# A change to a kernel

A Trainium2 kernel in Tile for eight cores. Each change is traced through the code before it is run; then its result is given, and at the end why.

## The inputs

From the reference program:

~~~python
kernel_name = 'mk_macaron_d1_jaxref_r8_440fea'
~~~

The reference program's inputs, by name, type and shape, before any split over the cores:

~~~text
L0_attn_x: bfloat16 [8, 256, 256]
L0_attn_Wq: bfloat16 [256, 256]
L0_attn_bq: bfloat16 [256]
L0_attn_Wk: bfloat16 [64, 256]
L0_attn_bk: bfloat16 [64]
L0_attn_Wv: bfloat16 [64, 256]
L0_attn_bv: bfloat16 [64]
L0_attn_Wo: bfloat16 [256, 256]
L0_attn_bo: bfloat16 [256]
L0_attn_q_gain: bfloat16 [16]
L0_ffn_router_w: bfloat16 [8, 256]
L0_ffn_gate_w: bfloat16 [8, 512, 256]
L0_ffn_up_w: bfloat16 [8, 512, 256]
L0_ffn_down_w: bfloat16 [8, 256, 512]
~~~

## The kernel

This version passes the check below. Parts that the changes do not touch are left out, as marked.

~~~python
import numpy as np
import concourse.bass as bass
import concourse.tile as tile
from concourse import mybir
from concourse.masks import make_identity
BF = mybir.dt.bfloat16
F32 = mybir.dt.float32
I32 = mybir.dt.int32
ALU = mybir.AluOpType
ACT = mybir.ActivationFunctionType
AX = mybir.AxisListType
NE, I, H, S = 8, 512, 256, 256
NH, NKV, HD = 16, 4, 16
NC = 4
NS = 120
LN_EPS = 1e-5
RMS_EPS = 1.1920929e-07
TOP_P = 0.9
GAIN_SAFE = 8.0
EXP_SET, SILU_SET = "natural_log_exp_and_others", "silu_and_others"
def input_shard_spec():
    all8 = ("core_a", "core_b", "hbm")
    return {
        "L0_attn_x": (all8, None, None),
        "L0_ffn_gate_w": (all8, None, None),
        "L0_ffn_up_w": (all8, None, None),
        "L0_ffn_down_w": (all8, None, None),
    }
def _rope_table():
    inv = 1.0 / 10000.0 ** (np.arange(0, HD, 2, dtype=np.float32) / HD)
    fr = np.outer(np.arange(S, dtype=np.float32), inv).astype(np.float32)
    c, s = np.cos(fr), np.sin(fr)
    return np.concatenate([c, c, s, -s], axis=1).astype(np.float32)
def _tie_table():
    t = np.zeros((128, NE, NE), np.float32)
    for e in range(NE):
        t[:, e, :e] = -1e-38
    return t.reshape(128, NE * NE)
class Buf:
    def __init__(self, plan, make, tag=None):
        self.plan, self.make, self.tag = plan, make, tag
        self._t = None
        self.writers, self.readers, self.users = [], [], 0
        self.held = False
        self.bank = None
    @property
    def t(self):
        if self._t is None:
            self._t = self.make()
        return self._t
    def __getitem__(self, k):
        return self.t[k]
class View:
    def __init__(self, buf, part):
        self.buf, self.part = buf, part
    def __getitem__(self, k):
        return self.part(self.buf[:])[k]
class Op:
    __slots__ = ("eng", "dur", "fn", "alts", "deps", "bufs", "prio", "seq", "end", "start", "bl", "ndep", "kids", "ready", "name", "extra")
LAT = {"PE": 0.20, "ACT": 0.16, "DVE": 0.17, "POOL": 0.12, "DMA": 0.0, "SEND": 0.0, "REG": 0.0}
ORDER = ("DMA", "SEND", "REG", "PE", "DVE", "ACT", "POOL")
HOLD = 0.6
SLACK = 0.25
class Plan:
    def __init__(self, slots):
        self.ops, self.slots, self.prio, self.extra, self.slow = [], slots, 0, 0.0, 1.0
    def buf(self, make, tag=None, psum=False):
        b = Buf(self, make, tag)
        if psum:
            b.bank = ("", -1.0)
        return b
    def op(self, eng, dur, fn, r=(), w=(), after=(), hold=(), name="", extra=0.0):
        o = Op()
        o.alts = dict(zip(eng, dur)) if isinstance(eng, (list, tuple)) else None
        o.eng, o.dur = (eng[0], dur[0]) if o.alts else (eng, dur * self.slow if eng == "PE" else dur)
        o.fn, o.prio, o.seq, o.name, o.extra = fn, self.prio, len(self.ops), name, extra or self.extra
        deps = {id(a): a for a in after}
        for b in r:
            for p in b.writers:
                deps[id(p)] = p
        for b in w:
            for p in b.readers:
                deps[id(p)] = p
        o.deps = list(deps.values())
        o.bufs = list({id(b): b for b in (*r, *w, *hold)}.values())
        for b in o.bufs:
            b.users += 1
        for b in r:
            b.readers.append(o)
        for b in w:
            if b.readers:
                b.readers, b.writers = [], []
            b.writers.append(o)
        o.end = None
        self.ops.append(o)
        return o
    def run(self, warm=None, since=0.0, warm2=None, first=None, late={}, pace=0.11):
# ... lines 98 to 111 left out
        def enter(o):
            for e in o.alts or (o.eng,):
                pool[e].append(o)
# ... lines 115 to 118 left out
        while done < len(self.ops):
# ... lines 120 to 123 left out
            for e in ORDER:
# ... lines 125 to 127 left out
                for o in pool[e]:
                    if o.ready > t + 1e-9:
                        continue
                    if o.alts and e != o.eng and (avail[o.eng] <= t + 1e-9 and o.name in ("qT", "kT") or o.prio and o.name in ("qT", "kT") or t + o.alts[e] > max(avail[o.eng], t) + o.dur + SLACK):
                        continue
                    need = {}
# ... lines 134 to 138 left out
                    if any(b.bank and b.bank[0] != e and t + 1e-9 < b.bank[1] for b in o.bufs):
                        continue
                    if best is None or (o.prio, -o.bl, o.seq) < (best.prio, -best.bl, best.seq):
                        best = o
                if best is None:
                    continue
                o = best
                dur = o.alts[e] if o.alts else o.dur
                if any(h.prio < o.prio and t + 1e-9 < h.ready < t + HOLD * dur for h in pool[e]):
                    continue
                for q in o.alts or (e,):
# ... lines 150 to 177 left out
        if warm:
# ... lines 179 to 182 left out
            for o in order:
# ... lines 184 to 190 left out
                for k in range(int((o.start - a - margin) / pace)):
                    w = Op()
                    w.eng, w.alts, w.fn, w.start, w.end, w.name, w.prio = "PE", None, warm, a + pace * k, a + pace * k + 0.066, "warm", 0
                    fill.append(w)
                last = o.end
            order = sorted(order + fill, key=lambda o: o.start)
        self.order, self.ops = order, []
        for o in order:
            o.fn(o.eng) if o.alts else o.fn()
def pe(*cols):
    return sum(max(c, 8) * 0.000513 + 0.0015 for c in cols)
def dve(n, rate=1.0):
    return 0.063 + n / 960.0 / rate
def act(n):
    return 0.055 + n / 1200.0
def pl(n):
    return 0.1 + n * 0.0022
def kernel(tc, ins, outs):
# ... lines 209 to 215 left out
    V, A, G, T = nc.vector, nc.scalar, nc.gpsimd, nc.tensor
    P = Plan({"gu": 3, "at": 4, "sg": 6, "a": 6})
# ... lines 218 to 223 left out
    ):
        cnt = [0]
        def sb(name, shape, dt=F32):
            cnt[0] += 1
            n = f"{name}_{cnt[0]}"
            return P.buf(lambda: cp.tile(shape, dt, name=n))
        def at(name, shape, dt=F32):
            return P.buf(lambda: pa.tile(shape, dt, name=name, tag="at"), "at", True)
        def gu(name, shape, dt=F32):
            return P.buf(lambda: pg.tile(shape, dt, name=name, tag="gu"), "gu", True)
        def ff(name):
            return P.buf(lambda: fp.tile([128, 4, NS], BF, name=name, tag=name), name)
        op = P.op
        def copy(n, dst, src, r, w, name="", first="DVE", rate=2):
            eng = ("DVE", "ACT") if first == "DVE" else ("ACT", "DVE")
            cost = {"DVE": dve(n, rate), "ACT": act(n)}
            op(eng, [cost[e] for e in eng],
               lambda e: V.tensor_copy(out=dst(), in_=src()) if e == "DVE" else A.copy(out=dst(), in_=src()), r=r, w=w, name=name)
# ... lines 242 to 255 left out
        def load(eng, buf, dst, src, at_us):
            eng.dma_start(out=dst, in_=src)
            arrive.append((at_us, buf))
# ... lines 259 to 277 left out
        for us, buf in arrive:
            dma = op("DMA", us - last_at, lambda: None, w=[buf], after=[dma] if last_at else [])
            last_at = us
        tie = lambda: tab[:, 0:64].rearrange("p (a b) -> p a b", a=NE)
        rope = lambda: tab[:, 64:128].rearrange("p (t c) -> p t c", t=2)
        ident = sb("ident", [128, 128], BF)
        op("POOL", 1.6, lambda: make_identity(nc, ident[:]), w=[ident])
        upper = sb("upper", [128, 128], BF)
        slot = sb("slot", [128, NS, NE], BF)
        def f():
            G.memset(upper[:], 1.0)
            G.affine_select(out=upper[:], in_=upper[:], pattern=[[1, 128]], compare_op=ALU.is_gt, fill=0.0,
                            base=0, channel_multiplier=-1)
            G.iota(slot[:], pattern=[[1, NS], [0, NE]], base=1, channel_multiplier=0, allow_small_or_imprecise_dtypes=True)
        op("POOL", 2.2, f, w=[upper, slot], after=[])
        ones = sb("ones", [128, 128], BF)
        op("DVE", 0.15, lambda: V.memset(ones[:], 1.0), w=[ones])
        eps = sb("eps", [128, 1])
        op("DVE", 0.06, lambda: V.memset(eps[:], LN_EPS), w=[eps])
        act_set = [None]
        def use_set(name, after=()):
            act_set[0] = P.buf(None)
            return op("ACT", 1.3, lambda: A.preload_act_table_set(name), after=after, w=[act_set[0]], name="set")
        use_set(EXP_SET)
        mw = [sb(f"mw{c}", [128, 768], BF) for c in range(NC)]
        W = [cp.tile([128, NE, 768], BF, name=f"W{c}") for c in range(NC)]
        Wgu = [P.buf(None) for _ in range(NC)]
        Wd = [P.buf(None) for _ in range(NC)]
        every = [cp.tile([128, 8, H], BF, name=f"every{t}") for t in range(2)]
# ... lines 307 to 311 left out
        def send(dst, src, sem):
            inc = cc.remote_dma_broadcast_einops(dst, src, remote_sem=sem, repeat="R p f -> S p R f")
            waits.append((sem, inc, dst))
        def flush():
            for sem, inc, dst in waits:
                cc.wait_inc(sem, inc, acquire=[dst])
            waits.clear()
        sends = []
        def prep(c, lo, hi, sem, wbufs, us):
            tp = gu("tpw", [128, 6, 128], BF)
            for k in range(lo // 256, hi // 256):
                for hc in range(2):
# ... lines 324 to 326 left out
                    else:
                        b = wd_n
                        src = lambda hc=hc: wd_n[:, hc, c * 128:(c + 1) * 128]
                    op("PE", 0.107, lambda k=k, hc=hc, src=src: T.transpose(tp[:, 2 * k + hc, :], src(), ident[:]),
                       r=[b, ident], w=[tp], name=f"tpw{c}.{k}")
            n = hi - lo
            mwb = P.buf(None)
            copy(n, lambda: mw[c][:, lo:hi], lambda: tp[:, lo // 128:hi // 128, :].rearrange("p a b -> p (a b)"), [tp], [mwb], f"mw{c}",
                 "DVE" if c == 0 else "ACT")
            sends.append(op("POOL", 0.05, lambda: send(W[c][:, :, lo:hi], mw[c][:, lo:hi], sem), r=[mwb], after=sends[-1:], name="send"))
            o = op("SEND", us, lambda: None, after=sends[-1:], w=wbufs, name="arrive")
            return o
        op("SEND", 5.1, lambda: None)
        prep(0, 0, 512, cc.sems[NC + 2], [Wgu[0]], 3.5)
        prep(0, 512, 768, cc.sems[0], [Wd[0]], 1.46)
        for c in range(1, NC):
            if c < NC - 1:
                prep(c, 0, 768, cc.sems[c], [Wgu[c], Wd[c]], 4.4)
            else:
                prep(c, 0, 512, cc.sems[c], [Wgu[c]], 2.95)
                prep(c, 512, 768, cc.sems[NC + 3], [Wd[c]], 1.46)
        arr = op("POOL", 0.0, flush, after=sends, name="flush")
        W_ready = arr
        cmask = sb("cmask", [128, 4, 128], BF)
# ... lines 351 to 357 left out
        def memsets():
# ... lines 359 to 364 left out
            for t in range(2):
# ... lines 366 to 370 left out
                G.memset(sqb[t][:], 16.0 * RMS_EPS)
        op("POOL", 5.0, memsets, w=[cmask, cmaskT, *qpad, *kpad, *vaug, *sqb, *Pwpad], after=[arr], name="memsets")
        rwT = sb("rwT", [128, 2, 8])
        rwh, rwl = sb("rwh", [128, 2, 8], BF), sb("rwl", [128, 2, 8], BF)
        tpr = at("tpr", [128, 2, 8], BF)
        def f():
            for hc in range(2):
                T.transpose(tpr[:, hc, :], rwn[:, hc * 128:(hc + 1) * 128], ident[0:8, 0:8])
        op("PE", 0.13, f, r=[rwn, ident], w=[tpr], name="tpr")
        rwb = sb("rwb", [128, 2, 8], BF)
        op("DVE", dve(16), lambda: V.tensor_copy(out=rwb[:], in_=tpr[:]), r=[tpr], w=[rwb], name="rwb")
        srp = at("srp", [128, 8])
        def f():
            for hc in range(2):
                T.matmul(srp[:], lhsT=ones[:], rhs=rwb[:, hc, :], start=(hc == 0), stop=(hc == 1))
        op("PE", 0.06, f, r=[ones, rwb], w=[srp], name="srp")
        op("DVE", dve(16), lambda: V.scalar_tensor_tensor(out=rwT[:], in0=srp[:].unsqueeze(1).to_broadcast([128, 2, 8]), scalar=-1.0 / H,
                                                         in1=rwb[:], op0=ALU.mult, op1=ALU.add), r=[srp, rwb], w=[rwT], name="rwT")
        def split(n, src, hi, lo, r, w):
            op("DVE", dve(n), lambda: V.tensor_copy(out=hi(), in_=src()), r=r, w=w, name="split")
            op("DVE", dve(n), lambda: V.tensor_tensor(out=lo(), in0=src(), in1=hi(), op=ALU.subtract), r=r + w, w=w, name="split")
        split(16, lambda: rwT[:], lambda: rwh[:], lambda: rwl[:], [rwT], [rwh, rwl])
        def rsqrt(n, out_, src, srcv, bias=None):
            op("ACT", 0.1 + n / 1200, lambda: A.activation(out=out_[:], in_=srcv(), func=ACT.Ln, bias=bias[:] if bias else 0.0, scale=1.0),
               r=[src, act_set[0]] + ([bias] if bias else []), w=[out_], name="ln")
            op("ACT", 0.1 + n / 1200, lambda: A.activation(out=out_[:], in_=out_[:], func=ACT.Exp, scale=-0.5), r=[out_, act_set[0]], w=[out_], name="rs")
        xns = []
        def normalise(src, srcv, mv, mvv, rs, rsv):
            xn = sb("xn", [128, H], BF)
            xns.append(op("DVE", dve(256), lambda: V.tensor_scalar(out=xn[:], in0=srcv(), scalar1=mvv(), scalar2=rsv(),
                                                                   op0=ALU.subtract, op1=ALU.mult), r=[src, mv, rs], w=[xn], name="xn"))
            return xn
        def ln_transposed(src, srcv, t):
# ... lines 404 to 409 left out
            def f():
                for hc in range(2):
                    T.transpose(tp[:, hc, :], xn[:, hc * 128:(hc + 1) * 128], ident[:])
            op("PE", pe(128, 128), f, r=[xn, ident], w=[tp], name="tpx")
            xT = sb(f"xT{t}", [128, 2, 128], BF)
            copy(256, lambda: xT[:], lambda: tp[:], [tp], [xT], "xT", "ACT")
            return xT
        def router(lraw, lrawv, rs, n):
            lt, mx, pr, sm = sb("lt", [128, n, 8]), sb("rmx", [128, n]), sb("pe", [128, n, 8]), sb("sm", [128, n])
            op("DVE", dve(8 * n), lambda: V.tensor_copy(out=lt[:], in_=lrawv()), r=[lraw], w=[lt], name="lt")
            op("DVE", dve(8 * n), lambda: V.tensor_reduce(out=mx[:], in_=lt[:], axis=AX.X, op=ALU.max, negate=True), r=[lt], w=[mx], name="mx")
# ... lines 421 to 451 left out
                def g(t=t, w_=w_, kp=kp):
                    op("DVE", 0.08, lambda: V.scalar_tensor_tensor(out=kp[:], in0=ex[:, t], scalar=thr[:, t:t + 1], in1=pr[:, t],
                                                                  op0=ALU.is_le, op1=ALU.mult), r=[ex, thr, pr], w=[kp])
                    op("DVE", 0.08, lambda: V.tensor_scalar(out=w_[:], in0=kp[:], scalar1=rc[:, t:t + 1], scalar2=0.5,
                                                           op0=ALU.mult, op1=ALU.mult), r=[kp, rc], w=[w_])
# ... lines 457 to 460 left out
        PT = [sb(f"PT{t}", [NS, NE, 128], BF) for t in range(2)]
# ... lines 462 to 464 left out
        def positions(keep, t, prev):
            ps = at("pos", [128, NE])
            def f():
                T.matmul(ps[:], lhsT=upper[:], rhs=keep[:], start=True, stop=prev is None)
                if prev is not None:
                    T.matmul(ps[:], lhsT=ones[:], rhs=prev[:], start=False, stop=True)
            op("PE", 0.08, f, r=[upper, keep, ones] + ([prev] if prev is not None else []), w=[ps], name="pos")
            v = sb("v", [128, NE], BF)
            op("DVE", 0.08, lambda: V.scalar_tensor_tensor(out=v[:], in0=ps[:], scalar=1.0, in1=keep[:], op0=ALU.add, op1=ALU.mult),
               r=[ps, keep], w=[v], name="v")
            return v
        def overflow_flag(keep, unsafe=None):
            ps = at("cnt", [1, NE])
            def f():
                for t in range(2):
                    T.matmul(ps[:], lhsT=ones[:, 0:1], rhs=keep[t][:], start=(t == 0), stop=(t == 1))
            op("PE", 0.08, f, r=[ones, *keep], w=[ps], name="cnt")
            m, fl = sb("cmax", [1, 1]), sb("flag", [1, 1], I32)
            op("DVE", 0.08, lambda: V.tensor_reduce(out=m[:], in_=ps[:], axis=AX.X, op=ALU.max), r=[ps], w=[m])
            op("DVE", 0.08, lambda: V.tensor_scalar(out=fl[:], in0=m[:], scalar1=NS + 0.5, scalar2=unsafe[0:1, 0:1] if unsafe else None,
                                                           op0=ALU.is_gt, **({"op1": ALU.max} if unsafe else {})),
               r=[m] + ([unsafe] if unsafe else []), w=[fl])
            return fl
        def one_hot(v, t, behind=False):
            halves = [(0, 4), (4, 8)]
            for lo, hi in halves:
                P.prio = int(behind and lo > 0)
                op("DVE", dve(NS * (hi - lo), 2), lambda lo=lo, hi=hi: V.tensor_tensor(
                    out=Pt[t][:, :, lo:hi], in0=v[:, lo:hi].unsqueeze(1).to_broadcast([128, NS, hi - lo]), in1=slot[:, :, lo:hi], op=ALU.is_equal),
                    r=[v, slot], w=Pth[t][lo // 4:(hi + 3) // 4], name="P")
            P.prio = 0
        def gather_tokens(xn, first=()):
            gats, banks = [], [(at if k > (2 if first else 1) else gu)("xgp", [128, NS, 4]) for k in range(4)]
            begun = set()
            for t in range(2):
                for k, ps in enumerate(banks):
                    eh, hc = k // 2, k % 2
                    def f(t=t, eh=eh, hc=hc, ps=ps, k=k):
                        T.matmul(ps[:], lhsT=xn[t][:, hc * 128:(hc + 1) * 128], rhs=Pt[t][:, :, eh * 4:eh * 4 + 4],
                                 start=k not in begun, stop=k in begun)
                        begun.add(k)
                    gats.append(op("PE", pe(4 * NS), f, r=[xn[t], Pth[t][eh]], w=[ps], after=first, name="gat", extra=32.0 - k))
                    if t:
                        copy(512, lambda eh=eh, hc=hc: xg[eh][hc][:].rearrange("p e s -> p s e"), lambda ps=ps: ps[:], [ps], [xg[eh][hc]], "xg",
                             "ACT" if hc == 0 else "DVE", 1)
            return gats
        def weighted(wq, t, bank, extra=0.0, after=(), eng="DVE"):
            op(eng, dve(1024, 2) if eng == "DVE" else 2.4, lambda: (V if eng == "DVE" else G).tensor_tensor(
                out=Pw[t][:, 0:NS], in0=Pt[t][:], in1=wq[:].unsqueeze(1).to_broadcast([128, NS, NE]), op=ALU.mult), r=[*Pth[t], wq] + ([b for x in xg for b in x] if after else []), w=[Pw[t]], name="Pw")
            tp, prio = bank("tpP", [128, NE, 128], BF), P.prio
            if t:
                P.prio = 0
            def f():
                for e in range(NE):
                    T.transpose(tp[:, e, :], Pw[t][:, :, e], ident[:])
            op("PE", pe(*[128] * 8), f, r=[Pw[t], Pwpad[0], ident], w=[tp], after=after, name="tpP", extra=extra)
            P.extra, most = 5.0, P.extra
            for k in range(2):
                q = slice(4 * k, 4 * k + 4)
                copy(512, lambda q=q: PT[t][:, q], lambda q=q: tp[0:NS, q], [tp, *(b for x in xg for b in x)], [PT[t]], "PT", "ACT")
            P.prio, P.extra = prio, most
        class Experts:
            def __init__(self, tag, major, x=None):
                self.tag = tag
                self.accb = P.buf(lambda: pacc.tile([128, 2, 256], F32, name="acc" + tag, tag="acc"), psum=True)
                self.sgs = []
                self.y = {}
                self.count = [0] * NE
                self.first = True
                self.scattered = 0
                self.x, self.after = x, []
                for n, unit in enumerate(major):
                    self.unit(unit, n)
            def unit(self, unit, n):
# ... lines 539 to 544 left out
                def mm(dst, off):
                    for j, (e, c) in enumerate(unit):
                        for hc in range(2):
                            T.matmul(dst[:, j, :], lhsT=W[c][:, e, off + hc * 128:off + (hc + 1) * 128],
                                     rhs=xg[e // 4][hc][:, e % 4, :], start=(hc == 0), stop=(hc == 1))
                wr = [Wgu[c] for c in cs]
                go = op("PE", pe(*[NS] * 8), lambda: mm(g, 0), r=wr + src, w=[g], after=[W_ready], name="g", extra=rest + 2.5)
                self.sgs += [op("ACT", act(4 * NS), lambda: A.activation(out=sg[:], in_=g[:], func=ACT.Silu), r=[g, act_set[0]], w=[sg], name="sg")]
                op("PE", pe(*[NS] * 8), lambda: mm(u, 256), r=wr + src, w=[u], name="u", extra=rest + 2.0)
                op("DVE", dve(4 * NS), lambda: V.tensor_tensor(out=a[:], in0=sg[:], in1=u[:], op=ALU.mult), r=[sg, u], w=[a], name="a")
                if n == 5 and self.x is not None:
# ... lines 556 to 560 left out
                def down():
                    for j, (e, c) in enumerate(unit):
                        k = self.count[e]
                        self.count[e] += 1
                        T.matmul(self.y[e // 2][:, e % 2, :], lhsT=a[:, j, :], rhs=W[c][:, e, 512:768],
                                 start=(k == 0 and self.count[e ^ 1] == 0), stop=(k == NC - 1), skip_group_check=True)
                op("PE", pe(*[256] * 4), down, r=[a] + [Wd[c] for c in cs], w=[self.y[p] for p in pairs], name="down", extra=rest)
                for e, c in unit:
                    self.left = getattr(self, "left", [NC] * NE)
# ... lines 570 to 572 left out
            def finish(self, e):
# ... lines 574 to 579 left out
                def f():
                    for t in range(2):
                        T.matmul(self.accb[:, t, :], lhsT=PT[t][:, e, :], rhs=ysb[e][:],
                                 start=self.first, stop=last and t == 1, skip_group_check=True)
                        self.first = False
                op("PE", pe(256, 256), f, r=[*PT, ysb[e]], w=[self.accb], after=self.after, name="scat")
            def residual(self, x, go):
                def f():
                    T.matmul(self.accb[:].rearrange("p a b -> p (a b)"), lhsT=ident[:], rhs=x[:].rearrange("p a b -> p (a b)"),
                             start=True, stop=False, skip_group_check=True)
                self.first = False
                self.after = [op("PE", pe(512), f, r=[x, ident], w=[self.accb], after=[go], name="scat")]
        PARTS = [(t, h, h + 128) for t in range(2) for h in (0, 128)]
        class ByTile(Experts):
            def finish(self, e):
                y = self.y[e // 2]
                rest = 1.58 * (NE - e) + 2.0
                op(("ACT", "DVE"), (act(256), dve(256)), lambda q: (V.tensor_copy if q == "DVE" else A.copy)(out=ysb[e][:], in_=y[:, e % 2, :]),
                   r=[y], w=[ysb[e]], name="ysb", extra=rest)
            def scatter(self, k):
                t, lo, hi = PARTS[k]
                acc = P.buf(lambda: pacc.tile([128, 128], F32, name="acco0", tag="acc"), psum=True) if k == 0 else at(f"acco{k}", [128, hi - lo])
                for e in range(NE):
                    op("PE", pe(hi - lo), lambda e=e: T.matmul(acc[:], lhsT=PT[t][:, e, :], rhs=ysb[e][:, lo:hi], start=(e == 0), stop=(e == NE - 1)),
                       r=[PT[t], ysb[e]], w=[acc], name="scat", extra=2.0 - 0.3 * k)
                return acc
            def add(self, k, acc):
                t, lo, hi = PARTS[k]
                op("DVE", dve(hi - lo), lambda: V.tensor_tensor(out=mine[t][:, lo:hi], in0=acc[:], in1=x2[t][:, lo:hi], op=ALU.add),
                   r=[acc, x2[t]], w=[mineh[k]], name=f"fin{k}", extra=2.0)
                op("POOL", 0.3, lambda: send(every[t][:, :, lo:hi], mine[t][:, lo:hi], outsem[k]), r=[mineh[k]], name="gather", extra=2.0)
        def warmer(name, pool=pacc, tag="acc"):
            b = P.buf(lambda: pool.tile([128, 512], F32, name=name, tag=tag))
            return lambda: T.matmul(b[:, 0:128], lhsT=ones[:], rhs=ones[:], start=True, stop=True)
        CHUNKED = [[(eh * 4 + j, c) for j in range(4)] for c in range(NC) for eh in range(2)]
        BY_EXPERT = [[(e, c) for c in range(NC)] for e in range(NE)]
        def load_flag(flag, after):
            got = []
            op("REG", 0.0, lambda: got.append(nc.values_load(flag[0:1, 0:1], min_val=0, max_val=1)), r=[flag], after=after, name="reg")
            return got
        def overflow(over, vs, wqs, xn, acc, more=lambda: None):
            with tc.If(over[0] > 0):
# ... lines 622 to 627 left out
                if late:
                    zero = sb("zero", [128, 1], BF)
                    V.memset(zero[:], 0.0)
                    acc = pa.tile([128, 2, 256], F32, name="acco", tag="at")
                    T.matmul(acc[:].rearrange("p a b -> p (a b)"), lhsT=ones[:], rhs=zero[:].to_broadcast([128, 512]), start=True, stop=False, skip_group_check=True)
                with tc.For_i(0, 2, 1):
                    for t in range(2):
                        V.tensor_scalar(out=vs[t][:], in0=vs[t][:], scalar1=-float(NS), scalar2=None, op0=ALU.add)
                        V.tensor_tensor(out=Pt[t][:], in0=vs[t][:].unsqueeze(1).to_broadcast([128, NS, NE]), in1=slot[:], op=ALU.is_equal)
                    with tc.For_i(0, NE, 1) as e:
                        one = bass.ds(e, 1)
                        pick = lambda t: Pt[t][:, :, one].rearrange("p s o -> p (s o)")
                        ps = pg.tile([128, 2, NS], F32, name="xgp", tag="gu")
# ... lines 641 to 644 left out
                        ps = pa.tile([NS, 1], F32, name="wsp", tag="at")
                        tp = pa.tile([NS, 2, 128], BF, name="tpP", tag="at")
                        for t in range(2):
                            T.matmul(ps[:], lhsT=pick(t), rhs=wqs[t][:, one], start=(t == 0), stop=(t == 1))
                            T.transpose(tp[:, t], pick(t), ident[:])
                        V.tensor_copy(out=wse[:], in_=ps[:])
                        V.tensor_copy(out=pte[:], in_=tp[:])
                        g = pg.tile([128, 4, NS], F32, name="g", tag="gu")
                        u = pg.tile([128, 4, NS], F32, name="u", tag="gu")
# ... lines 654 to 660 left out
                        y = pg.tile([NS, H], F32, name="y", tag="gu")
# ... lines 662 to 671 left out
        def ffn1_pre():
            tp = at("tpraw", [128, 2, 2, 128], BF)
            def f():
                for t in range(2):
                    for hc in range(2):
                        T.transpose(tp[:, t, hc, :], xin[:, t, hc * 128:(hc + 1) * 128], ident[:])
            op("PE", 0.43, f, r=[xin, ident], w=[tp], name="tpraw")
            xr = sb("xr", [128, 2, 2, 128], BF)
            copy(512, lambda: xr[:], lambda: tp[:], [tp], [xr], "xr", "ACT")
# ... lines 681 to 687 left out
            def f():
                for t in range(2):
                    for hc in range(2):
                        for k, w_ in enumerate((rwh, rwl)):
                            T.matmul(lg[:, t], lhsT=xr[:, t, hc, :], rhs=w_[:, hc, :], start=(hc == k == 0), stop=(hc == k == 1))
            op("PE", 0.25, f, r=[xr, rwh, rwl], w=[lg], name="lg")
            xn = [normalise(xin, lambda t=t: xin[:, t, :], mv, lambda t=t: mv[:, t, 0:1], rs, lambda t=t: rs[:, t:t + 1])
                  for t in range(2)]
            return xn, router(lg, lambda: lg[:], rs, 2)
        def ffn2_pre(yq, t):
            st, mv, rs = sb("lnst", [128, 6]), sb("lnmv", [128, 2]), sb("lnrs", [128, 1])
            op("DVE", dve(256), lambda: V.bn_stats(out=st[:], in_=yq[:, 0:256]), r=[yq], w=[st], name="bn")
            op("DVE", 0.08, lambda: V.bn_aggr(out=mv[:], in_=st[:]), r=[st], w=[mv], name="aggr")
            rsqrt(1, rs, mv, lambda: mv[:, 1:2], eps)
            keep, wq, late, prs = router(yq, lambda: yq[:, 256:264].unsqueeze(1), rs, 1)
            nb, xn = sb("nb", [128, 1]), sb("xn", [128, H], BF)
            op("DVE", 0.07, lambda: V.scalar_tensor_tensor(out=nb[:], in0=mv[:, 0:1], scalar=-1.0, in1=rs[:], op0=ALU.mult, op1=ALU.mult),
               r=[mv, rs], w=[nb], name="nb")
            xns.append(op("ACT", act(256), lambda: A.activation(out=xn[:], in_=yq[:, 0:256], func=ACT.Identity, scale=rs[:, 0:1], bias=nb[:]),
                          r=[yq, rs, nb], w=[xn], after=prs, name="xn"))
            op("ACT", act(256), lambda: A.copy(out=x2[t][:], in_=yq[:, 0:256]), r=[yq], w=[x2[t]], after=xns[-1:], name="x2")
            return xn, keep[0], wq[0], late[0], prs[0]
        kT = [sb("kT", [128, 256], BF)]
        kTh = [P.buf(None) for _ in range(2)]
        wqkvT = sb("wqkvT", [128, 2, 384], BF)
        woT = sb("woT", [128, 2, 264], BF)
        wol = sb("wol", [128, 2, 8], BF)
        boc = sb("boc", [1, 264], BF)
        bol = sb("bol", [1, 8], BF)
        gaink = sb("gaink", [128, 20])
        def attn_weights():
            tp = gu("tpwa", [128, 2, 3, 128], BF)
            def f():
                for hc in range(2):
                    for r in range(2):
                        T.transpose(tp[:, hc, r, :], wq_n[:, r, hc * 128:(hc + 1) * 128], ident[:])
                    T.transpose(tp[:, hc, 2, :], wkv_n[:, hc * 128:(hc + 1) * 128], ident[:])
            op("PE", 0.4, f, r=[wq_n, wkv_n, ident], w=[tp])
            op("ACT", act(768), lambda: A.copy(out=wqkvT[:], in_=tp[:].rearrange("p a b c -> p a (b c)")), r=[tp], w=[wqkvT])
            op("DVE", 0.07, lambda: V.memset(gaink[:], 4.0), w=[gaink])
            op("DVE", 0.08, lambda: V.tensor_copy(out=gaink[:, 0:16], in_=gain_bf[:]), r=[gain_bf, gaink], w=[gaink])
        def out_weights():
            tp2 = gu("tpwo", [128, 2, 2, 128], BF)
            def f():
                for hc in range(2):
                    for r in range(2):
                        T.transpose(tp2[:, hc, r, :], wo_n[:, r, hc * 128:(hc + 1) * 128], ident[:])
            op("PE", 0.27, f, r=[wo_n, ident], w=[tp2])
            op("ACT", act(512), lambda: A.copy(out=woT[:, :, 0:256], in_=tp2[:].rearrange("p a b c -> p a (b c)")), r=[tp2], w=[woT])
            w2, bt, c2 = gu("w2", [128, 2, 8]), gu("bt", [128, 2]), gu("c2", [1, 8])
            def f():
                for eh in range(2):
                    for k in range(4):
                        T.matmul(w2[:, eh], lhsT=wo_n[:, k // 2, eh * 128:(eh + 1) * 128], rhs=(rwh, rwl)[k % 2][:, k // 2, :],
                                 start=(k == 0), stop=(k == 3))
                for hc in range(2):
                    T.matmul(bt[:, hc:hc + 1], lhsT=bo[:, hc * 128:(hc + 1) * 128], rhs=ones[0:1, 0:1], start=True, stop=True)
            op("PE", 0.5, f, r=[wo_n, rwh, rwl, bo, ones], w=[w2, bt], name="w2")
            split(16, lambda: w2[:], lambda: woT[:, :, 256:264], lambda: wol[:], [w2], [woT, wol])
            bT = sb("bT", [128, 2], BF)
            op("DVE", 0.07, lambda: V.tensor_copy(out=bT[:], in_=bt[:]), r=[bt], w=[bT])
            def f():
                for k in range(4):
                    T.matmul(c2[:], lhsT=bT[:, k // 2:k // 2 + 1], rhs=(rwh, rwl)[k % 2][:, k // 2, :], start=(k == 0), stop=(k == 3))
            op("PE", 0.2, f, r=[bT, rwh, rwl], w=[c2], name="c2")
            op("DVE", dve(256, 2), lambda: V.tensor_copy(out=boc[:, 0:256], in_=bo[:]), r=[bo], w=[boc])
            split(8, lambda: c2[:], lambda: boc[:, 256:264], lambda: bol[:], [c2], [boc, bol])
        def bounds():
            ga, gm, unsafe = sb("ga", [128, 16]), sb("gm", [128, 1]), sb("unsafe", [128, 1])
            op("DVE", 0.08, lambda: V.tensor_scalar(out=ga[:], in0=gain_bf[:], scalar1=4.0, scalar2=None, op0=ALU.mult),
               r=[gain_bf], w=[ga])
            op("DVE", 0.08, lambda: V.scalar_tensor_tensor(out=ga[:], in0=gain_bf[:], scalar=-4.0, in1=ga[:], op0=ALU.mult, op1=ALU.min),
               r=[gain_bf, ga], w=[ga])
            op("DVE", 0.08, lambda: V.tensor_reduce(out=gm[:], in_=ga[:], axis=AX.X, op=ALU.min, negate=True), r=[ga], w=[gm])
            op("DVE", 0.08, lambda: V.tensor_scalar(out=unsafe[:], in0=gm[:], scalar1=4.0 * GAIN_SAFE, scalar2=None, op0=ALU.is_gt),
               r=[gm], w=[unsafe])
            for t in range(2):
                op("POOL", 0.15, lambda t=t: G.tensor_copy(out=qpad[t][:, :, :, 16], in_=ga[:].rearrange("p (g r) -> p r g", g=4)),
                   r=[ga], w=[qpad[t]])
            return unsafe
        def qk(src, srcv, t, with_v=True):
            hT = ln_transposed(src, srcv, t)
            qT = sb("qT", [128, 4, 128], BF)
            qkv, qkva = at("qkv", [128, 384]), gu("qkva", [128, 384])
            for o_ in (qkv, qkva):
                op("PE", pe(384), lambda o_=o_: T.matmul(o_[:], lhsT=ones[0:1, :], rhs=bqkv[:], start=True, stop=False), r=[ones, bqkv], w=[o_], name="bias")
            for o_ in (qkv, qkva):
                def f(o_=o_):
                    for hc in range(2):
                        T.matmul(o_[:], lhsT=hT[:, hc, :], rhs=wqkvT[:, hc, :], start=False, stop=(hc == 1))
                op("PE", pe(384, 384), f, r=[hT, wqkvT], w=[o_], name="qkv", extra=200.0 if o_ is qkv else 0.0)
            sq = sqb[t]
            op("ACT", act(320), lambda: A.activation(out=sq[:, :, 0:16], in_=qkva[:, 0:320].rearrange("p (a b) -> p a b", a=20), func=ACT.Square),
               r=[qkva], w=[sq], name="sq")
            qkz = lambda: qkv[:, 0:320].rearrange("p (a b) -> p a b", a=20)
            ss, rr = sb("ss", [128, 20]), sb("rr", [128, 20])
            ta, tb = sb("ta", [128, 20, 16]), sb("tb", [128, 20, 16])
            rp = lambda a, b: rope()[:, t, a:b].unsqueeze(1).to_broadcast([128, 20, b - a])
            op("DVE", dve(320), lambda: V.tensor_tensor(out=ta[:], in0=qkz(), in1=rp(0, 16), op=ALU.mult), r=[qkv, tab], w=[ta], name="ta")
            op("DVE", dve(340), lambda: V.tensor_reduce(out=ss[:], in_=sq[:], axis=AX.X, op=ALU.add), r=[sq], w=[ss], name="ss")
            rsqrt(20, rr, ss, lambda: ss[:])
            op("DVE", dve(20), lambda: V.tensor_tensor(out=rr[:], in0=rr[:], in1=gaink[:], op=ALU.mult), r=[rr, gaink], w=[rr], name="gain")
            op("DVE", dve(160), lambda: V.tensor_tensor(out=tb[:, :, 0:8], in0=qkz()[:, :, 8:16], in1=rp(16, 24), op=ALU.mult),
               r=[qkv, tab], w=[tb], name="tb")
            op("DVE", dve(160), lambda: V.tensor_tensor(out=tb[:, :, 8:16], in0=qkz()[:, :, 0:8], in1=rp(24, 32), op=ALU.mult),
               r=[qkv, tab], w=[tb], name="tb")
            op("DVE", dve(320), lambda: V.tensor_tensor(out=ta[:], in0=ta[:], in1=tb[:], op=ALU.add), r=[ta, tb], w=[ta], name="rope")
            if with_v:
                op("ACT", act(64), lambda: A.copy(out=vaug[t][:, :, 0:16], in_=qkva[:, 320:384].rearrange("p (a b) -> p a b", a=4)),
               r=[qkva], w=[vaug[t]], name="v")
            op("DVE", dve(64), lambda: V.tensor_tensor(out=kpad[t][:, :, 0:16], in0=ta[:, 16:20, :],
                                                      in1=rr[:, 16:20].unsqueeze(2).to_broadcast([128, 4, 16]), op=ALU.mult),
               r=[ta, rr], w=[kpad[t]], name="kpad")
            op("DVE", dve(256), lambda: V.tensor_tensor(
                out=qpad[t][:, :, :, 0:16], in0=ta[:, 0:16, :].rearrange("p (g r) d -> p r g d", g=4),
                in1=rr[:, 0:16].rearrange("p (g r) -> p r g", g=4).unsqueeze(3).to_broadcast([128, 4, 4, 16]), op=ALU.mult),
               r=[ta, rr], w=[qpad[t]], name="qpad")
            if t:
                one = gu("tpq", [128, 5, 128], BF)
                tps = View(one, lambda x: x[:, 0:2]), View(one, lambda x: x[:, 2:5])
                banks = one, one
            else:
                tps = banks = at("tpq", [128, 2, 128], BF), gu("tpk", [128, 3, 128], BF)
            def f(h):
                if h:
                    T.transpose(tps[1][:, 2, :], kpad[t][:].rearrange("p a b -> p (a b)"), ident[:])
                for r in range(2):
                    T.transpose(tps[h][:, r, :], qpad[t][:, 2 * h + r].rearrange("p a b -> p (a b)"), ident[:])
            for h in range(2):
                op("PE", pe(*[128] * (2 + h)), lambda h=h: f(h), r=[qpad[t], ident] + ([kpad[t]] if h else []), w=[banks[h]], name="tpq", extra=95.0)
            most, P.extra = P.extra, 95.0
            copy(256, lambda: qT[:, 0:2], lambda: tps[0][:], [banks[0]], [qT], "qT", "DVE" if t else "ACT")
            copy(128, lambda: kT[0][:, t * 128:(t + 1) * 128], lambda: tps[1][:, 2, :], [banks[1]], [kTh[t]], "kT")
            copy(256, lambda: qT[:, 2:4], lambda: tps[1][:, 0:2], [banks[1]], [qT], "qT")
            P.extra = most
            return qT
        def true_max(src, srcv, t):
            nk = t + 1
            qT = qk(src, srcv, t, False)
            nr = 4 // nk
            for g in range(4):
                for rp_ in range(0, 4, nr):
                    sps = gu("sps", [128, nr, nk * 128])
                    def f(g=g, rp_=rp_, sps=sps):
                        T.matmul(sps[:, :, t * 128:(t + 1) * 128], lhsT=ident[:], rhs=cmask[:, 0:nr, :],
                                 start=True, stop=False, skip_group_check=True)
                        for j in range(nr):
                            T.matmul(sps[:, j, :], lhsT=qT[32 * g:32 * g + 32, rp_ + j, :],
                                     rhs=kT[0][32 * g:32 * g + 32, 0:nk * 128],
                                     start=False, stop=(j == nr - 1), skip_group_check=True)
                    op("PE", pe(nr * 128, 512), f, r=[qT, *kTh[:nk], cmask, ident], w=[sps], name="sps")
                    op("DVE", dve(512), lambda g=g, rp_=rp_, sps=sps: V.tensor_reduce(
                        out=qpad[t][:, rp_:rp_ + nr, g, 16], in_=sps[:], axis=AX.X, op=ALU.max, negate=True),
                       r=[sps], w=[qpad[t]], name="max")
        exps = []
        def attention(src, srcv, t, qT2):
            nk = t + 1
            P.prio = 1
            xh, xl, xhT = sb("xh", [128, H], BF), sb("xl", [128, H], BF), sb("xhT", [128, 2, 128], BF)
            op(("ACT", "POOL"), (act(256), 0.6), lambda e: A.copy(out=xh[:], in_=srcv()) if e == "ACT" else G.tensor_copy(out=xh[:], in_=srcv()),
               r=[src], w=[xh], name="xh")
            op("POOL", 0.7, lambda: G.tensor_tensor(out=xl[:], in0=srcv(), in1=xh[:], op=ALU.subtract), r=[src, xh], w=[xl], name="xl")
            tpx = at("tpxh", [128, 2, 128], BF)
            def f():
                for hc in range(2):
                    T.transpose(tpx[:, hc, :], xh[:, hc * 128:(hc + 1) * 128], ident[:])
            op("PE", pe(128, 128), f, r=[xh, ident], w=[tpx], name="tpxh")
            copy(256, lambda: xhT[:], lambda: tpx[:], [tpx], [xhT], "xhT", "ACT")
            yq = at("yq", [128, 264])
            def f():
                T.matmul(yq[:], lhsT=ones[0:1, :], rhs=boc[:], start=True, stop=False, skip_group_check=True)
                T.matmul(yq[:, 256:264], lhsT=ones[0:1, :], rhs=bol[:], start=False, stop=False, skip_group_check=True)
                for x in (xh, xl):
                    T.matmul(yq[:, 0:256], lhsT=ident[:], rhs=x[:], start=False, stop=False, skip_group_check=True)
                for hc in range(2):
                    for w_ in (rwh, rwl):
                        T.matmul(yq[:, 256:264], lhsT=xhT[:, hc, :], rhs=w_[:, hc, :], start=False, stop=False, skip_group_check=True)
            op("PE", pe(264, 8, 256, 256, 8, 8, 8, 8) + 0.1, f, r=[ones, boc, bol, xh, xl, ident, xhT, rwh, rwl], w=[yq], name="yres")
            P.prio = 0
            pts = {}
            for g in range(4):
                for kt in reversed(range(nk)):
                    sps = gu("spt", [128, 4, 128])
                    op("PE", pe(512), lambda g=g, kt=kt, sps=sps: T.matmul(
                        sps[:], lhsT=kT[0][32 * g:32 * g + 32, kt * 128:(kt + 1) * 128], rhs=qT2[32 * g:32 * g + 32], start=True, stop=True),
                        r=[kTh[kt], qT2], w=[sps], name="spt", extra=90.0 - 10 * t - g)
                    pt = sb("pt", [128, 4, 128], BF)
                    exps.append(op("ACT", act(512), lambda pt=pt, sps=sps: A.activation(out=pt[:], in_=sps[:], func=ACT.Exp),
                                   r=[sps, act_set[0]], w=[pt], name="exp", extra=90.0 - 10 * t - g))
                    if kt == t and g % 2 == 0:
                        op("POOL", 0.58, lambda pt=pt: G.affine_select(out=pt[:], in_=pt[:], pattern=[[0, 4], [1, 128]],
                                                                      compare_op=ALU.is_ge, fill=0.0, base=0, channel_multiplier=-1),
                           r=[pt], w=[pt], name="aff")
                    elif kt == t:
                        op("DVE", dve(512, 2), lambda pt=pt: V.tensor_tensor(out=pt[:], in0=pt[:], in1=cmaskT[:], op=ALU.min),
                           r=[pt, cmaskT], w=[pt], name="mask")
                    pts[g, kt] = pt
            P.extra = 70.0 if t else 76.0
            for h in range(2):
                both = at("ops", [128, 512])
                ops = View(both, lambda x: x[:, 0:136].rearrange("p (a b) -> p a b", a=8))
                for g in range(2 * h, 2 * h + 2):
                    def f(g=g, ops=ops):
                        for r in range(4):
                            for kt in range(nk):
                                T.matmul(ops[:, 4 * (g % 2) + r, :], lhsT=pts[g, kt][:, r, :], rhs=vaug[kt][:, g, :],
                                         start=(kt == 0), stop=(kt == nk - 1))
                    op("PE", 0.12 * nk, f, r=[*[pts[g, kt] for kt in range(nk)], *vaug[:nk]], w=[both], name="pv")
                rec, on = sb("rec", [128, 8]), sb("on", [128, 8, 16], BF)
                op("DVE", 0.11, lambda ops=ops, rec=rec: V.reciprocal(out=rec[:], in_=ops[:, :, 16]), r=[both], w=[rec], name="rec")
                op("DVE", dve(128), lambda ops=ops, rec=rec, on=on: V.tensor_tensor(
                    out=on[:], in0=ops[:, :, 0:16], in1=rec[:].unsqueeze(2).to_broadcast([128, 8, 16]), op=ALU.mult), r=[both, rec], w=[on], name="on")
                tp3 = View(both, lambda x: x[:, 256:320].bitcast(BF))
                op("PE", pe(128), lambda on=on, tp3=tp3: T.transpose(tp3[:], on[:].rearrange("p a b -> p (a b)"), ident[:]), r=[on, ident], w=[both], name="tpo")
                oT = sb("oT", [128, 128], BF)
                copy(128, lambda oT=oT: oT[:], lambda tp3=tp3: tp3[:], [both], [oT], "oT")
                def f(h=h, oT=oT):
                    T.matmul(yq[:], lhsT=oT[:], rhs=woT[:, h, :], start=False, stop=False, skip_group_check=True)
                    T.matmul(yq[:, 256:264], lhsT=oT[:], rhs=wol[:, h, :], start=False, stop=(h == 1), skip_group_check=True)
                op("PE", pe(264, 8), f, r=[oT, woT, wol], w=[yq], name="yps")
            return yq
        x1 = sb("x1", [128, 2, H])
        x2 = [sb(f"x2_{t}", [128, H]) for t in range(2)]
        mine = [sb(f"mine{t}", [128, H], BF) for t in range(2)]
        mineh = [P.buf(None) for k in range(4)]
        outsem = [cc.sems[k] for k in (NC, NC + 1, NC + 4, NC + 5)]
        with tc.manual_schedule(engines={mybir.EngineType.PE, mybir.EngineType.Activation, mybir.EngineType.DVE, mybir.EngineType.Pool}):
            P.prio = 0
            xn, (keep, wq, late, pr) = ffn1_pre()
            use_set(SILU_SET, pr)
            v = [positions(keep[t], t, keep[0] if t else None) for t in range(2)]
            for t in range(2):
                one_hot(v[t], t)
            gats = gather_tokens(xn)
            P.prio = 1
            for g in late:
                g()
            P.prio = 0
            for t in range(2):
                weighted(wq[t], t, gu, 3.0, gats)
            P.prio = 1
            flag = overflow_flag(keep, bounds())
            P.prio = 0
            f1 = Experts("f1", CHUNKED, x=xin)
            flag = load_flag(flag, f1.sgs[-1:])
            attn_weights()
            P.extra = 30.0
            out_weights()
            P.extra = 0.0
            use_set(EXP_SET, f1.sgs)
            P.run(warmer("warm1"), 5.0)
            def args1(t):
                return f1.accb, lambda: f1.accb[:, t, :], t
            def copy1():
                op("ACT", act(512), lambda: A.copy(out=x1[:], in_=f1.accb[:]), r=[f1.accb], w=[x1], after=xns[-2:], name="x1")
            def more1():
                use_set(EXP_SET)
                for t in range(2):
                    true_max(*args1(t))
            overflow(flag, v, wq, xn, f1.accb, more1)
            pre = []
            qTs = {}
            for t in range(2):
                P.extra, P.prio, P.slow = (0.0 if t else 60.0), t, (1.6 if t else 1.0)
                qTs[t] = qk(*args1(t))
            P.prio = 1
            P.extra = 0.0
            copy1()
            P.prio = 0
            exps.clear()
            P.slow = 1.5
            for t in range(2):
                yq = attention(x1, lambda t=t: x1[:, t, :], t, qTs[t])
                P.extra = 64.0 if t else 60.0
                pre.append(ffn2_pre(yq, t))
            P.extra = 0.0
            xn, keep, wq, late, pr = zip(*pre)
            use_set(SILU_SET, [*pr, xns[-1]])
            v = []
            for t in range(2):
                P.extra = 62.0 if t else 40.0
                v.append(positions(keep[t], t, keep[0] if t else None))
                one_hot(v[t], t, t == 0)
            P.extra = 0.0
            gats = gather_tokens(xn, exps)
            for t in range(2):
                P.prio, P.extra = 1, (0.0 if t else 30.0)
                late[t]()
                weighted(wq[t], t, at, 9.0 if t else 0.0, gats if t else (), "DVE" if t else "POOL")
                P.extra, P.slow = 0.0, 1.0
            P.prio = 1
            flag = overflow_flag(keep)
            P.prio = 0
            f2 = ByTile("f2", BY_EXPERT)
            accs = [f2.scatter(k) for k in range(2)]
# ... lines 983 to 987 left out
            for k in (2, 3):
                f2.add(k, f2.scatter(k))
            op("POOL", 0.0, flush, after=P.ops[-1:], name="flush")
            P.run()
        for t in range(2):
# ... lines 993 to 995 left out
~~~

## The check

Each version is built for the chip and then run in the instruction-level simulator with its race detector on. The run must end, and the outputs must be finite and agree with the reference within bounds. A version can fail by a data race, a semaphore race, a deadlock, NaN or inf, wrong values, a read of memory that it has not written, or a refusal by the build. The simulator fills memory that was never written with NaN and refuses most reads of bytes that still belong to an earlier tile. Tile gives a tile its slot at its first write; tiles of one tag take their slots in the order in which the code first writes them, while other ready work may be reordered; a deadlock over slots is found when the kernel is built. The race detector takes semaphore waits and drains, with what follows from them, as order. Queue order serves between TensorE's matmuls and transposes, except in the row-tile case below; on another engine it does not order a compute instruction's write after an earlier compute instruction's read, whatever the distance. It also counts as data races, when nothing orders them, two engines on one PSUM bank and 32-partition quadrant, reads included; two matmuls from different row tiles of one tiling mode into one bank and quadrant; and two Pool instructions in which different Q7 cores both read or both write the same 16 partitions, the cores being counted from each operand's start partition. A wait on an engine's compute instruction covers its earlier compute instructions. Most reads of SBUF or PSUM bytes last written under another tensor's name are refused, padding included.

## Change 1, to the kernel above

~~~diff
--- before.py
+++ after.py
@@ -795,6 +795,7 @@
             if with_v:
                 op("ACT", act(64), lambda: A.copy(out=vaug[t][:, :, 0:16], in_=qkva[:, 320:384].rearrange("p (a b) -> p a b", a=4)),
                r=[qkva], w=[vaug[t]], name="v")
+            P.prio = 0
             op("DVE", dve(64), lambda: V.tensor_tensor(out=kpad[t][:, :, 0:16], in0=ta[:, 16:20, :],
                                                       in1=rr[:, 16:20].unsqueeze(2).to_broadcast([128, 4, 16]), op=ALU.mult),
                r=[ta, rr], w=[kpad[t]], name="kpad")
@@ -802,6 +803,7 @@
                 out=qpad[t][:, :, :, 0:16], in0=ta[:, 0:16, :].rearrange("p (g r) d -> p r g d", g=4),
                 in1=rr[:, 0:16].rearrange("p (g r) -> p r g", g=4).unsqueeze(3).to_broadcast([128, 4, 4, 16]), op=ALU.mult),
                r=[ta, rr], w=[qpad[t]], name="qpad")
+            P.prio = 0
             if t:
                 one = gu("tpq", [128, 5, 128], BF)
                 tps = View(one, lambda x: x[:, 0:2]), View(one, lambda x: x[:, 2:5])
~~~

### Trace

1. Hunk 1 adds `P.prio = 0` in `qk`, after the `with_v` copy and before the `kpad` op. Hunk 2 adds `P.prio = 0` after the `qpad` op and before the `tpq` tiles are chosen. Neither touches a buffer, bank, semaphore, tag, shape or index. Both alter only the planner's priority attribute for the ops that follow.

2. Which ops change priority? `Plan.op` stores `o.prio = self.prio`. The callers are `P.extra, P.prio, P.slow = (0.0 if t else 60.0), t, (1.6 if t else 1.0)` followed by `qTs[t] = qk(*args1(t))`, and `true_max` inside `more1`. For t=0 the priority is already 0, so nothing changes. For t=1 the ops up to and including `v` keep priority 1; `kpad`, `qpad`, two `tpq`, and the copies `qT`, `kT`, `qT` go from 1 to 0. The second assignment is redundant, since nothing between the two sets the priority.

3. Does the lowered value leak past `qk`? After the loop the code sets `P.prio = 1`, then `copy1()`, then `P.prio = 0`. At the next `qk` the tuple assignment sets it again. In the main path the leak closes there.

4. In `true_max`, `qk(src, srcv, t, False)` is followed by `sps` and `max` ops that inherit the priority. The entry value for `more1` comes from the last assignment before `overflow`: `P.prio = 0` precedes `f1 = Experts(...)`. Whether unit or finish leaves it otherwise is in left-out lines. At worst those ops share a lower number, and priority is no dependency.

5. What does priority decide? In `run`, `(o.prio, -o.bl, o.seq) < (best.prio, -best.bl, best.seq)` picks among ready ops, and `any(h.prio < o.prio and ...)` holds back a lower-ranked one. The alternate-engine test also reads it: `o.prio and o.name in ("qT", "kT")`. With priority 1, qT and kT of t=1 could not go to their second engine. With 0 that clause is false, while the first clause still bars it when the first engine is free, and the third when the alternative would end too late. So for t=1 `qT` or `kT` may now land on ACT.

6. Is ACT legal for those copies? `copy` emits `A.copy(out=dst(), in_=src())`, reading the BF16 PSUM tile `tpq` and writing SBUF. The Trainium skill's PSUM page lets ScalarE read any dtype from PSUM at element-aligned addresses. For t=0 the first qT has ACT as its first engine, so the form is in use.

7. Could two engines then read bank `one` of t=1 together? The three copies all read `one`, whose buffer was made with `psum=True`. The planner refuses an op when `b.bank[0] != e and t + 1e-9 < b.bank[1]`, a modelled time only. The real order comes from Tile, whose bank tracking serializes any same-bank pair of two engines within a tensor. The whole `one` is a single tile, so an ACT read and a DVE read there get a semaphore. No bank conflict follows.

8. Do data dependencies survive a reorder? `kpad` waits for `ta`, `rr` and earlier readers of `kpad[1]`; `qpad` likewise; `tpq` has `r=[qpad[t], ident]` plus `kpad[t]`. The copies list `[banks[..]]` and write `qT`, `kTh[t]`. The attention `spt` op reads `[kTh[kt], qT2]`. Deps are computed in creation order and the diff moves no op, so each edge is as before, and Tile derives its waits from the emitted order.

9. Can the new order break slots? Tags "gu" (3 slots) and "at" (4) are allotted by first write. `qkva` (gu) and `qkv` (at) of t=1 are written by ops still at priority 1; `tpq` of t=1 takes a gu slot when its transposes run. It depends through `ta`, `ss` and `rr` on those. Could it seize a gu slot that an earlier op needs? Its release needs only `qT` and `kT` copies, whose inputs are ready and which need no other slot. Attention's `spt` tiles are released by `exp`. Competing holders therefore drain. The slot count in `run` (`need`) is partly left out, but its use is for every op irrespective of priority.

10. Does a priority inversion stall the planner? Priority-0 ops waiting on priority-1 ancestors: the hold test only looks at `h.ready` within HOLD, on ops already in `pool`, so an unready descendant cannot block its ancestor. `bias` and `qkv` at priority 1 run when nothing of priority 0 is ready.

11. Forecast: a pure scheduling change. The riskiest access is a t=1 `qT` or `kT` copy moving to ACT beside a DVE read of `one`; the shared tile and Tile's same-bank ordering close it. Left-out slot lines leave a small deadlock risk. The expected result is a pass.

Verdict before the run: it passes the check (chance of passing: 88 in 100).

### Result

The version read memory that it had not written, or went out of bounds.

~~~text
concourse.bass_interp.WorkerFailure: Worker process crashed during simulation: 1 (exit code 1), 2 (exit code 1), 3 (exit code 1), 4 (exit code 1), 5 (exit code 1), 6 (exit code 1), 7 (exit code 1), 8 (exit code 1)
Worker 1 raised RuntimeError: Attempt to read data for psum tensor yq_1194 (id: 101) accessed memory that's potentially conflicting with
- qkv_1002 (line 231, id: 79)
~~~

## Trying a fix

A read of `yq_1194` met bytes last written under `qkv_1002`; both take tag "at". Only `yres` opens `yq` with `start=True`; `yps` adds with `start=False`. But `Plan.op` makes a writer wait for `b.readers`, never for `b.writers`, so no edge joins them. `yres` has priority 1, as `x1`, `xl` and `tpxh` before it; `yps` has 0. Hunk 1 lifts t=1's `kpad` to `qT`/`kT` copies to priority 0, which likely delayed that priority-1 chain until a `yps` came first in the slot `qkv` left. This repair orders `yps` after `yres`: naming `yq` in `r` picks up its writers and keeps the new priorities. The same slip: `qkv` after `bias`, mended alike, and `scatter`, whose `start` and `stop` follow `e`, mended by emission count.

~~~diff
--- before.py
+++ after.py
@@ -600,6 +600,10 @@
                 t, lo, hi = PARTS[k]
                 acc = P.buf(lambda: pacc.tile([128, 128], F32, name="acco0", tag="acc"), psum=True) if k == 0 else at(f"acco{k}", [128, hi - lo])
+                seen = []
                 for e in range(NE):
-                    op("PE", pe(hi - lo), lambda e=e: T.matmul(acc[:], lhsT=PT[t][:, e, :], rhs=ysb[e][:, lo:hi], start=(e == 0), stop=(e == NE - 1)),
+                    def f(e=e):
+                        T.matmul(acc[:], lhsT=PT[t][:, e, :], rhs=ysb[e][:, lo:hi], start=not seen, stop=len(seen) == NE - 1)
+                        seen.append(e)
+                    op("PE", pe(hi - lo), f,
                        r=[PT[t], ysb[e]], w=[acc], name="scat", extra=2.0 - 0.3 * k)
                 return acc
@@ -776,5 +780,5 @@
                     for hc in range(2):
                         T.matmul(o_[:], lhsT=hT[:, hc, :], rhs=wqkvT[:, hc, :], start=False, stop=(hc == 1))
-                op("PE", pe(384, 384), f, r=[hT, wqkvT], w=[o_], name="qkv", extra=200.0 if o_ is qkv else 0.0)
+                op("PE", pe(384, 384), f, r=[hT, wqkvT, o_], w=[o_], name="qkv", extra=200.0 if o_ is qkv else 0.0)
             sq = sqb[t]
             op("ACT", act(320), lambda: A.activation(out=sq[:, :, 0:16], in_=qkva[:, 0:320].rearrange("p (a b) -> p a b", a=20), func=ACT.Square),
@@ -907,5 +911,5 @@
                     T.matmul(yq[:], lhsT=oT[:], rhs=woT[:, h, :], start=False, stop=False, skip_group_check=True)
                     T.matmul(yq[:, 256:264], lhsT=oT[:], rhs=wol[:, h, :], start=False, stop=(h == 1), skip_group_check=True)
-                op("PE", pe(264, 8), f, r=[oT, woT, wol], w=[yq], name="yps")
+                op("PE", pe(264, 8), f, r=[oT, woT, wol, yq], w=[yq], name="yps")
             return yq
         x1 = sb("x1", [128, 2, H])
~~~

Every `yps` now follows its `yres`, so the opening matmul claims the slot and writes all 264 columns before anything accumulates. The slots should still drain: each `ops` tile is released by its `oT` copy without `yq`, and two `yq` tiles fit in four "at" slots. The added edges alter the planner's bottom levels, so another unordered pair or a slot deadlock in the left-out code may show. That risk is modest. Chance of passing: 82 in 100.

The patched version passed the check.

The patched version passes with hunk 1's priorities kept, and by the printed code naming `yq` in `r` of `yps` rules out the order that the message reports; it was not run on a chip. The chain also fixes the two `yps` of a tile in order, giving up that freedom. The three hunks ran together, and the `qkv` and `scatter` hunks are not proven needed; the `scatter` hunk adds no edge. Which op delayed `yres` rests on left-out planner lines.

## Why change 1 failed

The rule is in `Plan.op`: `r` adds earlier writers, `w` only earlier readers, so `w` alone gives two writers with no reader between them no edge. Before the change no data edge kept `yres` first either: `yps` needs `oT`, `woT`, `wol`, and `yres` needs `xh`, `xl`, `xhT`. Only priority and timing did.

A chip would be harmed (not run). The Trainium skill's PSUM page says a matmul without `first_mm` adds to whatever lies where the bit is set. The late `yres`, with `start=True`, would then clear the bits and overwrite columns 0 to 263, losing that `yps` contribution.

The trace in hindsight. Step 8 fell short: "Do data dependencies survive a reorder?" It followed `kpad`, `qpad`, `tpq`, the copies and `spt`, found each edge "as before", and stopped short of the accumulator. That edges are unchanged was taken to mean that every needed order is an edge. Setting `yres` (`start=True`) beside `yps` (`start=False`), both `w=[yq]`, would have shown an order that the printed `w` loop does not keep.

Step 4's "priority is no dependency" and step 11's "a pure scheduling change" hold as worded, but taking them as proof of safety rested on the same assumption; here the emission order that priority shapes stood in for a dependency. Step 10 even noted that priority-1 ops run when nothing of priority 0 is ready, but applied it to `bias` and `qkv`, not to `yres`. Step 8's remark that Tile derives waits from the emitted order holds and does not help: Tile faithfully keeps a wrong order. Step 11 left a small deadlock risk over slots; neither the message nor the patched version's run shows one. Step 11 also called a t=1 copy moving to ACT the riskiest access, which was false: the fault lay in the order of the writes to `yq`.

To carry over. When a change alters priorities in a planner that reorders ops, list the ops that write one PSUM accumulator and check that edges, direct or through other ops, put the `start=True` matmul before each `start=False` one, or that the flags are chosen as the matmuls are emitted, as `begun` does. Check whether the planner's `w=` orders a write after an earlier write at all.
